# A change to a kernel

A Trainium2 kernel in raw Bass. Each change is traced through the code before it is run; then its result is given, and at the end why.

## The inputs

From the reference program:

~~~python
kernel_name = 'mk_adj_preln_d4_adj_r2_604ab9'
~~~

The reference program's inputs, by name, type and shape:

~~~text
x: float32 [4096, 128]
adj: float32 [4096, 4096]
L0_gnn_W: float32 [128, 128]
L0_gnn_b: float32 [128]
L0_gnn_gamma: float32 [128]
L0_gnn_beta: float32 [128]
L1_gnn_W: float32 [128, 128]
L1_gnn_b: float32 [128]
L2_gnn_W: float32 [128, 128]
L2_gnn_B: float32 [128]
L2_gnn_mu: float32 [1]
L2_gnn_sigma: float32 [1]
L3_gnn_weight: float32 [128, 128]
L3_gnn_bias: float32 [128]
~~~

## The kernel

This version passes the check below. Parts that the changes do not touch are left out, as marked.

~~~python
import concourse.bass as bass
from concourse import mybir
from contextlib import ExitStack
P = 128
N = 4096
PANEL = 512
NP = N // PANEL
B = PANEL // P
NBLK = N // P
TILE_SLOTS = 9
S_SLOTS = 3
KEEP_AT, USE_AT = (0, 2, 3, 5), (-8, -6, -5, -4)
ONES_AHEAD = 2
KEPT_LOAD_AHEAD = 9
Y_SLOTS = 2
MAIN_BANKS, CHAIN_BANKS, SMALL_BANKS = 3, 2, 3
ROW_SUMS_BANK = ("main", 1)
IN, L0, L1A, L1B, L2, L3 = "input", 0, 1, 2, 3, 4
LN_EPS = 1e-5
BN_EPS = 1e-5
DEG_EPS = 1e-6
TINY = 1e-18
CUTOFF = 0.5
LAST_ROW_AFTER = (L0, 0, 4)
X_PAIR_BEHIND_VISIT = {NP - 1: 1, 2 * NP - 1: 2, 4 * NP - 1: 3}
FIRST_ROW = ("norm 0 norm 1", "scale 0 transpose 0", "scale 1 support 0", "transpose 1 support 1", "", "", "", "")
INPUT_ORDERS = {0: ("norm",), 4: ("scale", "transpose"), 5: ("support",)}
LN_SLOTS = 8
KEPT = ("x..x..x.",
# ... lines 30 to 33 left out
        "xx...xxx",
        "x..xx..x",
        "x..x...x")
HOLD = 7
def kept_in_dram(i, j):
    return KEPT[i][j] == "x"
def early_layer0(i, j):
    return j == i + 1 and i < 3
STAGES = {
    IN: [(0, "norm"), (0, "scale"), (0, "transpose"), (0, "support")],
    "batch_norm": [(0, "bn_apply"), (2, "untranspose"), (2, "norm"), (3, "scale")],
    L1A: [(2, "dense")],
    L1B: [(1, "dense"), (2, "norm"), (4, "transpose"), (6, "support")],
# ... lines 47 to 49 left out
MAKES = {("batch_norm", "scale"): (L1A, 2), (L1A, "dense"): (L1B, 2),
         (L1B, "support"): (L2, 2), (L2, "norm"): (L3, 1)}
def sweeps():
    up = range(NP)
    fresh_last = lambda i, rest: [*range(i - 1), *rest, *range(max(i - 1, 0), i)]
    rows = [(i, j, False, j <= i or early_layer0(i, j)) for i in up
            for j in ([0] if i == 1 else []) + fresh_last(i, range(NP - 1, i, -1))[:7 if i != 1 else 6] + [i]]
    l0 = [(i, j, True, False) for i in up for j in range(i + 1, NP) if not early_layer0(i, j)]
    l1a = [(i, j, True, False) for j in up for i in (0, 1)] + [(1, 0, False, True)]
    l1a += [(i, j, True, j < i) for i in range(2, NP) for j in fresh_last(i, range(i, NP))]
    turn = [(1, 1), (2, 2), (0, 0), (1, 0), (2, 1), (2, 0)]
    turn += [(i, j) for i in range(3, NP) for j in fresh_last(i, [i])]
    l1b = [(NP - 1 - i, NP - 1 - j, True, j < i) for i, j in turn]
    l2 = [(i, j, True, j < i) for i, j in turn]
    l3 = [(i, j, True, False) for i in up for j in range(i, NP)]
    return [(None, L0, rows), (L0, None, l0), (L1A, L1B, l1a), (L1B, L2, l1b), (L2, L3, l2), (L3, None, l3)]
class Step:
    def __init__(self, kind, layer=None, i=0, j=0, visit=None, k=None, e=None, bank=None, bank_uses=0, bank_free=None,
                 first=False, last=False, operand=None, products=0, ready=None, stages=None,
                 norm=None, ev=None, ev_free=0, rows=None, rows_free=0, ht=None, ht_free=0, ht_e=None,
                 support=None, diag_free=0, chain_count=0, main_count=0, n=None):
        self.kind, self.layer = kind, layer
        self.i, self.j, self.visit = i, j, visit
        self.k = k
        self.e, self.bank, self.bank_uses = e, bank, bank_uses
        self.bank_free = bank_free
        self.first, self.last = first, last
        self.operand, self.ready = operand, ready
        self.products, self.stages = products, stages
        self.norm = norm
        self.ev, self.ev_free = ev, ev_free
        self.rows, self.rows_free = rows, rows_free
        self.ht, self.ht_free, self.ht_e = ht, ht_free, ht_e
        self.support = support
        self.diag_free = diag_free
        self.chain_count, self.main_count = chain_count, main_count
        self.n = n
class Planner:
    def __init__(self):
        self.steps, self.visits = [], []
        self.tick = 0
        self.count = dict.fromkeys(["product", "main", "chain", "small", "norm", "first_norms", "result", "biased"], 0)
        self.readers = {"ev": [], "rows": [], "ht": []}
        self.open = []
        self.late = []
        self.made_by, self.due, self.made = {}, {}, {}
        self.silu_norms = []
        self.row_adds, self.row_visit = 0, None
        self.groups, self.bank_user = {}, {}
        self.size = {}
    def emit(self, kind, **fields):
        self.steps.append(Step(kind, **fields))
        return self.steps[-1]
    def small(self, kind, **fields):
        e = self.count["small"]
        self.count["small"] += 1
        return self.emit(kind, e=e, bank=e % SMALL_BANKS, bank_uses=e // SMALL_BANKS, **fields)
    def take(self, buffer):
        readers = self.readers[buffer]
        readers.append(None)
        n = len(readers) - 1
        return {buffer: n, buffer + "_free": readers[n - 2] + 1 if n >= 2 else 0}
    def stage(self, panel):
        _, what = panel.stages.pop(0)
        layer, i = panel.layer, panel.i
# ... lines 115 to 125 left out
                s.silu_free = self.silu_norms[s.silu - 2] + 1 if s.silu >= 2 else 0
                self.silu_norms.append(None)
            if layer == L3:
                s.result, s.bias3 = self.count["result"], self.made["bias3"]
                self.count["result"] += 1
        elif what == "untranspose":
            panel.e = self.small("untranspose", layer=layer, i=i, ev=panel.ev, ready=panel.ready).e
            self.readers["ev"][panel.ev] = panel.e
        elif what == "bn_apply":
            ev = self.take("ev")
            panel.ev, panel.ready = ev["ev"], ("bn_applied", i + 1)
            self.emit("bn_apply", i=i, **ev)
        elif what == "norm":
            s = self.emit("norm", layer=layer, i=i, norm=self.count["norm"], rows=None, e=None)
            self.count["norm"] += 1
            if layer == L1B:
                half = self.take("rows")
                panel.rows, s.rows, s.rows_free = half["rows"], half["rows"], half["rows_free"]
            if layer in ("batch_norm", L2):
                s.e = panel.e
            if layer == L1B:
                s.silu, s.biased = panel.silu, panel.biased
                self.silu_norms[s.silu] = s.norm
            panel.norm = s.norm
            made_by = ("norm", s.norm)
        elif what == "scale":
            s = self.emit("scale", layer=layer, i=i, norm=panel.norm)
# ... lines 153 to 168 left out
        if (layer, what) in MAKES:
# ... lines 170 to 172 left out
    def begin(self, layer, i, start, **fields):
        panel = Step("panel", layer=layer, i=i, stages=[(start + d, w) for d, w in STAGES[layer]], **fields)
        self.open.append(panel)
        return panel
# ... lines 177 to 179 left out
        def run(orders):
            words = orders.split()
            while words:
                what, i = words.pop(0), int(words.pop(0))
                if what == "product":
                    j = int(words.pop(0))
                    self.product(visit_of[i, j], L0, i, j, "chain")
                elif what == "degree_row":
                    self.made["degree_row", i] = self.small("degree_row", i=i).e
                else:
                    assert inputs[i].stages[0][1] == what, (what, i)
                    self.stage(inputs[i])
# ... lines 192 to 222 left out
    def run_due(self):
        for panel in self.open:
            while panel.stages and panel.stages[0][0] <= self.tick:
                self.stage(panel)
        self.open = [p for p in self.open if p.stages]
        ready = [t for t in self.late if self.due.get((t[1], t[3]), 1 << 30) <= self.tick]
        kept = [t for t in self.late if t[0] <= len(self.visits) - (HOLD)]
        if kept or ready:
            for t in ready + [t for t in kept if t not in ready]:
                self.late.remove(t)
                self.product(*t, "chain")
            self.run_due()
    def take_until(self, made, what):
        while what not in made:
            self.stage(next(panel for panel in self.open if panel.stages))
    def need(self, layer, j):
        self.take_until(self.made_by, (layer, j))
    def product(self, v, layer, i, j, kind):
        self.need(layer, j)
        key = (kind, layer, i)
        if key not in self.groups:
            taken = [g.bank for g in self.groups.values()]
            free = [(kind, b) for b in range(MAIN_BANKS if kind == "main" else CHAIN_BANKS)]
            if kind == "chain" and layer == L0:
                free += [("main", MAIN_BANKS - 1)]
            free = [b for b in free if b not in taken]
            bank = min(free, key=lambda b: (b[0] != kind, self.bank_user.get(b, (kind, 0))[1]))
            self.groups[key] = Step("group", bank=bank, products=0, bank_free=self.bank_user.get(bank, (kind, 0)))
        g = self.groups[key]
        g.products += 1
        last = g.products == self.size[key]
        k = self.count["product"]
        self.emit("product", k=k, visit=v, layer=layer, i=i, j=j, bank=g.bank, first=g.products == 1,
                  last=last, bank_free=g.bank_free, operand=self.made_by[layer, j])
        self.count["product"] += 1
        self.tick += 1
        if not last:
            return
        del self.groups[key]
        n = self.count[kind]
        self.count[kind] += 1
        self.bank_user[g.bank] = (kind, n + 1)
        if kind == "chain":
            self.emit("chain_evacuate", layer=layer, i=i, bank=g.bank, k=k, main_count=self.count["main"])
            self.made["partial", layer, i] = n + 1
            if (layer, i) == (L0, NP - 1):
                self.take_until(self.made, ("degree_row", i))
                self.emit("layer0_evacuate", i=i, chain_count=n + 1, e=self.made["degree_row", i])
        elif layer == L0:
            self.take_until(self.made, ("degree_row", i))
            self.emit("layer0_evacuate", i=i, bank=g.bank, k=k, chain_count=self.made["partial", layer, i],
                      e=self.made["degree_row", i])
        else:
            ev = self.take("ev")
            self.emit("main_evacuate", layer=layer, i=i, bank=g.bank, k=k,
                      chain_count=self.made.get(("partial", layer, i), 0), **ev)
            self.begin(layer, i, self.tick, ready=("main", n), **ev)
# ... lines 280 to 284 left out
        seeds, masks, freed, before = [], [], [], 0
# ... lines 286 to 288 left out
        def place(k, order, step):
            at.setdefault(k, []).append((order, step))
# ... lines 291 to 341 left out
        first, last = {}, {}
# ... lines 343 to 377 left out
            steps += [Step("load", visit=v) for v in loads.get(t, [])]
        self.steps = steps
    def run(self):
        all_sweeps = sweeps()
        for main, chain, tiles in all_sweeps:
            for i, _, m, ch in tiles:
                for key, on in ((("main", main, i), m), (("chain", chain, i), ch)):
                    self.size[key] = self.size.get(key, 0) + on
        for n, (main, chain, tiles) in enumerate(all_sweeps):
            if main == L1A:
                self.layer0_visits = len(self.visits)
            if chain == L0:
                self.first_sweep(tiles)
# ... lines 391 to 399 left out
            for i, j, m, ch in tiles:
                if (main, i, j) == (L0, 2, NP - 1):
                    self.emit("layer3_degrees")
                v = len(self.visits)
                self.visits.append(Step("visit", i=i, j=j))
                if m:
                    self.product(v, main, i, j, "main")
                if (main, i, j) == LAST_ROW_AFTER:
                    self.made["degree_row", NP - 1] = self.small("degree_row", i=NP - 1).e
                    self.product(self.last_row, L0, NP - 1, NP - 1, "chain")
                if ch:
                    if self.due.get((chain, j), 1 << 30) <= self.tick:
                        self.product(v, chain, i, j, "chain")
# ... lines 413 to 421 left out
def graph_layers_kernel(nc, x_in, adj_in, w0, b0, gamma, beta, w1, b1, w2, b2, mu, sigma, w3, b3, out):
    fp32, bf16 = mybir.dt.float32, mybir.dt.bfloat16
    ACT = mybir.ActivationFunctionType
    ALU = mybir.AluOpType
    steps, visits = Planner().run()
    with ExitStack() as ctx:
        def sb(name, shape):
            return ctx.enter_context(nc.sbuf_tensor(name, shape, fp32))
        def sem(name):
            return ctx.enter_context(nc.semaphore(name))
        kept = nc.dram_tensor("kept_weights", [NP, NP, P, B, PANEL], fp32, kind="Internal").ap()
# ... lines 433 to 437 left out
        partial = sb("partial", [P, NP, PANEL])
        row_acc = recips
        degree_rows = weights[:, 0:2].rearrange("p s b n -> p (s b) n")
        operand_of = {L0: operands[1], L1A: operands[0], L1B: operands[1], L2: operands[0], L3: operands[1]}
        support0 = operands[0]
        sums_t = sb("sums_t", [P, 2, PANEL])
# ... lines 444 to 451 left out
        col_vec = sb("col_vec", [P, 2])
        radial_in = sb("radial_in", [1, 2])
        radial = sb("radial", [P, 5])
        ident = sb("ident", [P, P])
# ... lines 456 to 458 left out
        minus_half = sb("minus_half", [P, NBLK])
# ... lines 460 to 464 left out
        ln_stats = sb("ln_stats", [P, B, 6])
        ln_mv = sb("ln_mv", [P, B, 2])
        ln_var = sb("ln_var", [P, LN_SLOTS, B])
        ln_negmean = sb("ln_negmean", [P, LN_SLOTS, B])
        ln_rstd = sb("ln_rstd", [P, LN_SLOTS, B])
        ln_scale = sb("ln_scale", [P, B])
        ln_shift = sb("ln_shift", [P, LN_SLOTS, B])
        bn_stats = sb("bn_stats", [P, NP, 6])
        bn_mv = sb("bn_mv", [P, 2])
        bn_var = sb("bn_var", [P, 1])
        bn_rstd = sb("bn_rstd", [P, 1])
        bn_affine = sb("bn_affine", [P, 3])
        def psum(name):
            return ctx.enter_context(nc.psum_tensor(name, [P, PANEL], fp32))
        banks = {("main", b): psum(f"main_{b}") for b in range(MAIN_BANKS)}
        banks.update({("chain", b): psum(f"chain_{b}") for b in range(CHAIN_BANKS)})
        small = [psum(f"small_{b}") for b in range(SMALL_BANKS)]
        row_sums = banks[ROW_SUMS_BANK][:, 0:NBLK]
        def by_block(ap):
            return ap.rearrange("p (b n) -> p b n", b=B)
# ... lines 485 to 487 left out
        consts_loaded = sem("consts_loaded")
# ... lines 489 to 493 left out
        products_done = sem("products_done")
        small_done = sem("small_done")
        small_taken = [sem(f"small_taken_{b}") for b in range(SMALL_BANKS)]
        main_taken = sem("main_taken")
        chain_taken = sem("chain_taken")
        rows_added = sem("rows_added")
        folds_done = sem("folds_done")
        sums_read = sem("sums_read")
        blocks_added = sem("blocks_added")
        layer0_out = sem("layer0_out")
        bn_applied = sem("bn_applied")
        normed = sem("normed")
        variance_ready = sem("variance_ready")
        rstd_ready = sem("rstd_ready")
        shift_ready = sem("shift_ready")
        degree_ready = sem("degree_ready")
        operand0_ready = sem("operand0_ready")
        diag_ready = sem("diag_ready")
# ... lines 512 to 515 left out
        bn_affine_ready = sem("bn_affine_ready")
# ... lines 517 to 526 left out
        dve_order = sem("dve_order")
        def on_all(v):
            return v.rearrange("(a n) -> a n", a=1).broadcast_to([P, P])
# ... lines 530 to 535 left out
        CONSTS_LOADED = 16 * len(consts)
        CONSTS_MADE = 4
        def wait_loaded(engine, v):
            engine.wait_ge(tile_loaded[visits[v].slot], 16 * visits[v].turn)
        def tile_of(v):
            slot = visits[v].slot
            return tiles[:, slot, :, :] if slot < TILE_SLOTS else weights[:, S_SLOTS - 1, :, :]
        def wait_taken(engine, e):
            engine.wait_ge(small_taken[e % SMALL_BANKS], e // SMALL_BANKS + 1)
        def wait_slot_free(engine, free):
            if free is None:
                return
            if free[0] == "stored":
                engine.wait_ge(weights_stored[free[1]], 16 * free[2])
            else:
                engine.wait_ge(products_done, free[1])
        def wait_weights(engine, ready):
            if ready[0] == "loaded":
                engine.wait_ge(weights_loaded[ready[1]], 16 * ready[2])
            else:
                engine.wait_ge(weights_masked, ready[1])
                if ready[2]:
                    engine.wait_ge(diagonal_cleared, ready[2])
        block = ctx.enter_context(nc.Block())
        @block.sync
        def _(sp):
            def load_x(pair):
                pair_blocks = slice(2 * B * pair, 2 * B * pair + 2 * B)
                sp.dma_start(x[:, pair_blocks, :], x_in[:, pair_blocks, :]).then_inc(x_loaded[pair], 16)
            load_x(0)
            for s in steps:
                if s.kind == "load":
                    v = visits[s.visit]
                    if v.before is not None:
                        old = visits[v.before]
                        if old.k:
                            sp.wait_ge(products_done, old.k)
                        if old.added:
                            sp.wait_ge(rows_added, old.added)
                        if old.radial:
                            sp.wait_ge(weights_masked, old.radial)
                    sp.dma_start(tile_of(s.visit), adj_in[v.i, v.j, :, :, :]).then_inc(tile_loaded[v.slot], 16)
                    if s.visit in X_PAIR_BEHIND_VISIT:
                        load_x(X_PAIR_BEHIND_VISIT[s.visit])
                elif s.kind == "radial_load":
                    sp.wait_ge(weights_stored[s.stored[0]], 16 * s.stored[1])
                    wait_slot_free(sp, s.free)
                    sp.dma_start(weights[:, s.n % S_SLOTS, :, :], kept[s.i, s.j, :, :, :])\
                        .then_inc(weights_loaded[s.n % S_SLOTS], 16)
        @block.gpsimd
        def _(pool):
            nc.gpsimd.memset(ident[:, :], 0.0).then_inc(zeroed, 1)
            nc.gpsimd.memset(ones[:, :], 1.0).then_inc(consts_made, 1)
            nc.gpsimd.memset(tiny[:, :], TINY).then_inc(consts_made, 1)
            nc.gpsimd.memset(minus_half[:, :], -0.5).then_inc(consts_made, 1)
            pool.wait_ge(zeroed, 1)
            nc.gpsimd.affine_select(out=ident[:, :], in_=ident[:, :], compare_op=ALU.not_equal, fill=1.0, base=0,
                                    pattern=[[-1, P]], channel_multiplier=1).then_inc(consts_made, 1)
            pool.wait_ge(consts_made, CONSTS_MADE)
            pool.wait_ge(first_consts_loaded, 32)
            for s in steps:
                if s.kind == "support" and s.layer == IN:
                    wait_taken(pool, s.e)
                    support = support0[:, B * s.i:B * s.i + B, :]
                    nc.gpsimd.tensor_tensor(support, support, bias_rows[:, 2, :].unsqueeze(1).broadcast_to([P, B, P]), ALU.add)\
                        .then_inc(support0_biased, 1)
                elif s.kind == "norm":
                    h = s.norm % LN_SLOTS
                    pool.wait_ge(variance_ready, s.norm + 1)
                    nc.gpsimd.tensor_tensor(ln_rstd[:, h, :], ln_var[:, h, :], minus_half[:, 0:B], ALU.pow)\
                        .then_inc(rstd_ready, 1)
                    if s.layer in (IN, "batch_norm"):
                        pool.wait_ge(rstd_ready, s.norm + 1)
                        nc.gpsimd.tensor_tensor(ln_shift[:, h, :], ln_negmean[:, h, :], ln_rstd[:, h, :], ALU.mult)\
                            .then_inc(shift_ready, 1)
                elif s.kind == "degrees":
                    blocks = slice(B * s.i, B * s.i + B)
                    pool.wait_ge(sums_read, s.i + 1)
                    nc.gpsimd.tensor_tensor(d0[:, blocks], deg_in[:, blocks], minus_half[:, 0:B], ALU.pow)\
                        .then_inc(degree_ready, 1)
                elif s.kind == "layer3_degrees":
                    pool.wait_ge(degree3_in_ready, 1)
                    nc.gpsimd.tensor_tensor(d3[:, :], deg3_in[:, 0, :], minus_half[:, :], ALU.pow)\
                        .then_inc(degree3_raw, 1)
                elif s.kind == "batch_norm":
                    pool.wait_ge(bn_variance_ready, 1)
                    nc.gpsimd.tensor_tensor(bn_rstd[:, :], bn_var[:, :], minus_half[:, 0:1], ALU.pow)\
                        .then_inc(bn_rstd_ready, 1)
                elif s.kind == "radial_mask" and s.i == s.j:
                    pool.wait_ge(weights_masked, s.ready[1])
                    w = weights[:, s.n % S_SLOTS, :, :]
                    nc.gpsimd.affine_select(out=w, in_=w, compare_op=ALU.not_equal, fill=0.0, base=0,
                                            pattern=[[-P, B], [1, PANEL]], channel_multiplier=-1)\
                        .then_inc(diagonal_cleared, 1)
        @block.scalar
        def _(act):
            order = [0]
            def then(ins):
                order[0] += 1
                ins.then_inc(act_order, 1)
                act.wait_ge(act_order, order[0])
# ... lines 637 to 642 left out
            for s in steps:
# ... lines 644 to 660 left out
                elif s.kind == "degrees":
# ... lines 662 to 669 left out
                    if s.diag_free:
                        act.wait_ge(small_done, s.diag_free)
                    for b in range(B):
                        last = nc.scalar.activation(diag[:, s.i % 2, b, :], ident[:, :], ACT.Copy,
                                                    scale=d0[:, B * s.i + b:B * s.i + b + 1])
                    last.then_inc(diag_ready, 1)
                elif s.kind == "degree_row":
                    nc.scalar.activation(degree_rows[:, s.i, :], small[s.bank][:, :], ACT.Copy)\
                        .then_inc(small_taken[s.bank], 1)
                elif s.kind == "scale":
                    h = s.norm % LN_SLOTS
                    act.wait_ge(shift_ready, s.first_norms + 1)
                    if s.layer == IN and s.rows_free:
                        act.wait_ge(small_done, s.rows_free)
                    for b in range(B):
                        to = rows[:, s.rows % 2, b, :] if s.layer == IN else operand_of[L1A][:, B * s.i + b, :]
                        last = nc.scalar.activation(to, x[:, B * s.i + b, :], ACT.Relu, scale=ln_rstd[:, h, b:b + 1],
                                                    bias=ln_shift[:, h, b:b + 1])
                    last.then_inc(normed, 1)
                elif s.kind == "bn_apply":
                    act.wait_ge(bn_affine_ready, 1)
                    if s.ev_free:
                        act.wait_ge(small_done, s.ev_free)
                    nc.scalar.activation(sums_t[:, s.ev % 2, :], partial[:, s.i, :], ACT.Relu,
                                         scale=bn_affine[:, 0:1], bias=bn_affine[:, 2:3]).then_inc(bn_applied, 1)
                elif s.kind == "dense" and s.layer == L1A:
                    silu_table = True
                    wait_taken(act, s.e)
                    to = operand_of[L1B][:, blocks, :]
                    nc.scalar.activation(to, to, ACT.Silu).then_inc(activated, 1)
                elif s.kind == "dense" and s.layer == L1B:
                    silu_table = True
                    wait_taken(act, s.e)
                    to = silu[:, s.silu % 2, :, :]
                    nc.scalar.activation(to, to, ACT.Silu).then_inc(activated, 1)
                elif s.kind == "dense" and s.layer == L3:
                    wait_taken(act, s.e)
                    act.dma_start(out[PANEL * s.i:PANEL * s.i + PANEL, :].rearrange("(b p) f -> p b f", p=P),
                                  scratch[:, s.result % 2, :, :]).then_inc(stored[s.result % 2], 16)
# ... lines 709 to 728 left out
                elif s.kind == "radial_store":
                    wait_weights(act, s.ready)
                    act.dma_start(kept[s.i, s.j, :, :, :], weights[:, s.n % S_SLOTS, :, :])\
                        .then_inc(weights_stored[s.n % S_SLOTS], 16)
            act.wait_ge(stored[0], 16 * (NP // 2))
            act.wait_ge(stored[1], 16 * (NP // 2))
        @block.vector
        def _(dve):
            order = [0]
            def then(ins):
                order[0] += 1
                ins.then_inc(dve_order, 1)
                dve.wait_ge(dve_order, order[0])
            def over_blocks(ap):
                return ap.unsqueeze(2).broadcast_to([P, B, P])
            def layer_norm(s, to):
                h = s.norm % LN_SLOTS
                xs = x[:, B * s.i:B * s.i + B, :]
                for b in range(B):
                    last = nc.vector.bn_stats(ln_stats[:, b, :], xs[:, b, :])
                then(last)
                for b in range(B):
                    last = nc.vector.bn_aggr(ln_mv[:, b, :], ln_stats[:, b, :])
                then(last)
                if s.layer in (IN, "batch_norm"):
                    if s.norm >= LN_SLOTS:
                        dve.wait_ge(normed, s.norm - LN_SLOTS + 1)
                    then(nc.vector.tensor_scalar(ln_negmean[:, h, :], ln_mv[:, :, 0], -1.0, None, ALU.mult))
                    nc.vector.tensor_scalar(ln_var[:, h, :], ln_mv[:, :, 1], LN_EPS, None, ALU.add)\
                        .then_inc(variance_ready, 1)
                    return
                nc.vector.tensor_scalar(ln_var[:, h, :], ln_mv[:, :, 1], LN_EPS, None, ALU.add)\
                    .then_inc(variance_ready, 1)
                then(nc.vector.tensor_tensor(scratch[:, s.norm % 2, :, :], xs, over_blocks(ln_mv[:, :, 0]), ALU.subtract))
                dve.wait_ge(rstd_ready, s.norm + 1)
                scale = ln_rstd[:, h, :]
                if s.layer == L2:
                    then(nc.vector.tensor_tensor(ln_scale[:, :], scale, d3[:, B * s.i:B * s.i + B], ALU.mult))
                    scale = ln_scale[:, :]
                nc.vector.scalar_tensor_tensor(out=to, in0=scratch[:, s.norm % 2, :, :], scalar=0.0, in1=over_blocks(scale),
                                               op0=ALU.max, op1=ALU.mult).then_inc(normed, 1)
            def add_bias(to, s, n):
                dve.wait_ge(small_done, s.e + 1)
                return nc.vector.tensor_tensor(to, by_block(small[s.bank][:, :]),
                                               bias_rows[:, n, :].unsqueeze(1).broadcast_to([P, B, P]), ALU.add)
            dve.wait_ge(consts_made, CONSTS_MADE)
            for s in steps:
# ... lines 776 to 792 left out
                elif s.kind == "layer3_degrees":
# ... lines 794 to 797 left out
                        .then_inc(degree3_in_ready, 1)
                    dve.wait_ge(degree3_raw, 1)
                    then(nc.vector.tensor_tensor(d3[:, :], d3[:, :], deg3_in[:, 1, :], ALU.mult))
                    dve.wait_ge(consts_loaded, CONSTS_LOADED)
                elif s.kind == "layer0_evacuate":
                    part = partial[:, s.i, :]
                    dve.wait_ge(chain_taken, s.chain_count)
                    if s.k is not None:
                        dve.wait_ge(products_done, s.k + 1)
                        nc.vector.tensor_tensor(part, banks[s.bank][:, :], part, ALU.add)\
                            .then_inc(main_taken, 1)
                        dve.wait_ge(main_taken, s.i + 1)
                    wait_taken(dve, s.e)
                    then(nc.vector.tensor_tensor(part, part, degree_rows[:, s.i, :], ALU.mult))
                    nc.vector.bn_stats(bn_stats[:, s.i, :], part).then_inc(layer0_out, 1)
                elif s.kind == "batch_norm":
                    dve.wait_ge(layer0_out, NP)
                    then(nc.vector.bn_aggr(bn_mv[:, :], bn_stats[:, :, :].rearrange("p n s -> p (n s)")))
                    nc.vector.tensor_scalar(bn_var[:, :], bn_mv[:, 1:2], BN_EPS, None, ALU.add)\
                        .then_inc(bn_variance_ready, 1)
                    dve.wait_ge(bn_rstd_ready, 1)
                    dve.wait_ge(consts_loaded, CONSTS_LOADED)
                    then(nc.vector.tensor_tensor(bn_affine[:, 0:1], bn_rstd[:, :], col_vec[:, 0:1], ALU.mult))
                    then(nc.vector.tensor_tensor(bn_affine[:, 1:2], bn_mv[:, 0:1], bn_affine[:, 0:1], ALU.mult))
                    nc.vector.tensor_tensor(bn_affine[:, 2:3], col_vec[:, 1:2], bn_affine[:, 1:2], ALU.subtract)\
                        .then_inc(bn_affine_ready, 1)
                    dve.wait_ge(small_done, s.e + 1)
                    then(nc.vector.tensor_copy(radial[:, 0:2], small[s.bank][:, P:P + 2]))
                    then(nc.vector.reciprocal(radial[:, 2:3], radial[:, 0:1]))
                    then(nc.vector.tensor_scalar(radial[:, 3:4], radial[:, 1:2], radial[:, 1:2], -2.0, ALU.mult, ALU.mult))
                    nc.vector.reciprocal(radial[:, 4:5], radial[:, 3:4]).then_inc(radial_ready, 1)
                    nc.vector.tensor_copy(bias3[:, :], small[s.bank][:, 0:P]).then_inc(small_taken[s.bank], 1)
                elif s.kind == "main_evacuate":
                    dve.wait_ge(products_done, s.k + 1)
                    if s.ev_free:
                        dve.wait_ge(small_done, s.ev_free)
                    to = sums_t[:, s.ev % 2, :]
                    if s.chain_count:
                        dve.wait_ge(chain_taken, s.chain_count)
                        nc.vector.tensor_tensor(to, banks[s.bank][:, :], partial[:, s.i, :], ALU.add)\
                            .then_inc(main_taken, 1)
                    else:
                        nc.vector.tensor_copy(to, banks[s.bank][:, :]).then_inc(main_taken, 1)
                elif s.kind == "norm":
                    xs = x[:, blocks, :]
                    if s.layer == IN and s.i % 2 == 0:
                        dve.wait_ge(x_loaded[s.i // 2], 16)
                    if s.e is not None:
                        dve.wait_ge(small_done, s.e + 1)
                        nc.vector.tensor_tensor(xs, xs, by_block(small[s.e % SMALL_BANKS][:, :]), ALU.add)\
                            .then_inc(small_taken[s.e % SMALL_BANKS], 1)
                        wait_taken(dve, s.e)
                    if s.layer == L1B:
                        dve.wait_ge(activated, s.biased + 1)
                        then(nc.vector.tensor_tensor(xs, xs, silu[:, s.silu % 2, :, :], ALU.add))
                    if s.layer == L1B:
                        if s.rows_free:
                            dve.wait_ge(small_done, s.rows_free)
                        layer_norm(s, rows[:, s.rows % 2, :, :])
                    elif s.layer == L2:
# ... lines 858 to 902 left out
        def _(pe):
            def wait_operand(made_by):
                what, n = made_by
                if what == "small":
                    wait_taken(pe, n)
                elif what == "activated":
                    pe.wait_ge(activated, n + 1)
                elif what == "norm":
                    pe.wait_ge(normed, n + 1)
            def wait_sums(ready):
                what, n = ready
                if what == "main":
                    pe.wait_ge(main_taken, n + 1)
                else:
                    pe.wait_ge(bn_applied, n)
            pe.wait_ge(consts_made, CONSTS_MADE)
            pe.wait_ge(first_consts_loaded, 32)
            for s in steps:
                if s.bank_uses:
                    pe.wait_ge(small_taken[s.bank], s.bank_uses)
                if s.kind == "product":
                    if s.layer == L2:
                        wait_weights(pe, s.ready)
                        moving = weights[:, s.n % S_SLOTS, :, :]
                    else:
                        wait_loaded(pe, s.visit)
                        moving = tile_of(s.visit)
                    if s.layer == L3 and s.i == s.j:
                        pe.wait_ge(ones_added, B * s.ones)
                    wait_operand(s.operand)
                    group, evacuations = s.bank_free
                    if s.first and s.bank == ROW_SUMS_BANK:
                        pe.wait_ge(sums_read, NP)
                    if s.first and evacuations:
                        pe.wait_ge(main_taken if group == "main" else chain_taken, evacuations)
                    bank = banks[s.bank]
                    for b in range(B):
                        if s.layer == L0:
                            pe.wait_ge(operand0_ready, B * s.operand[1] + b + 1)
                        last = nc.tensor.matmul(bank[:, :], operand_of[s.layer][:, B * s.j + b, :], moving[:, b, :],
                                                start=s.first and b == 0, stop=s.last and b == B - 1)
                    last.then_inc(products_done, 1)
                elif s.kind == "dense":
                    wait_sums(s.ready)
                    for b in range(B):
                        last = nc.tensor.matmul(small[s.bank][:, b * P:b * P + P],
                                                sums_t[:, s.ev % 2, b * P:b * P + P],
                                                w_sb[:, 3 if s.layer == L3 else 1, :], start=True, stop=True)
                    last.then_inc(small_done, 1)
                elif s.kind == "untranspose":
                    wait_sums(s.ready)
                    for b in range(B):
                        last = nc.tensor.transpose(small[s.bank][:, b * P:b * P + P],
                                                   sums_t[:, s.ev % 2, b * P:b * P + P], ident[:, :])
                    last.then_inc(small_done, 1)
                elif s.kind == "transpose":
                    pe.wait_ge(normed, s.norm + 1)
                    for b in range(B):
                        last = nc.tensor.transpose(small[s.bank][:, b * P:b * P + P], rows[:, s.rows % 2, b, :],
                                                   ident[:, :])
                    last.then_inc(small_done, 1)
                elif s.kind == "support":
                    w = 0 if s.layer == IN else 2
                    wait_taken(pe, s.ht_e)
                    for b in range(B):
                        last = nc.tensor.matmul(small[s.bank][:, b * P:b * P + P],
# ... lines 969 to 987 left out
_INS = ["x", "adj", "L0_gnn_W", "L0_gnn_b", "L0_gnn_gamma", "L0_gnn_beta", "L1_gnn_W", "L1_gnn_b", "L2_gnn_W",
        "L2_gnn_B", "L2_gnn_mu", "L2_gnn_sigma", "L3_gnn_weight", "L3_gnn_bias"]
_OUTS = [((4096, 128), "float32")]
def kernel(**inputs):
# ... lines 992 to 997 left out
    for name in _INS:
# ... lines 999 to 1004 left out
        args.append(nc.dram_tensor(f"in_{name}_dram", a.shape, _mybir.dt.from_np(a.dtype), kind="ExternalInput").ap())
    for i, (shape, dtype) in enumerate(_OUTS):
        dt = _mybir.dt.from_np(_np.dtype(dtype))
        args.append(nc.dram_tensor(f"out_{i}_dram", shape, dt, kind="ExternalOutput").ap())
# ... lines 1009 to 1013 left out
~~~

## The check

Each version is built for the chip and then run in the instruction-level simulator with its race detector on. The run must end, and the outputs must be finite and agree with the reference within bounds. A version can fail by a data race, a semaphore race, a deadlock, NaN or inf, wrong values, a read of memory that it has not written, or a refusal by the build. The simulator fills memory that was never written with NaN and refuses most reads of bytes that still belong to an earlier tile.

## Change 1, to the kernel above

~~~diff
--- before.py
+++ after.py
@@ -37,6 +37,8 @@
 HOLD = 7
 def kept_in_dram(i, j):
     return KEPT[i][j] == "x"
+def held_to_the_end(i):
+    return i == NP - 2
 def early_layer0(i, j):
     return j == i + 1 and i < 3
 STAGES = {
@@ -84,6 +86,7 @@
         self.diag_free = diag_free
         self.chain_count, self.main_count = chain_count, main_count
         self.n = n
+        self.held = False
 class Planner:
     def __init__(self):
         self.steps, self.visits = [], []
@@ -262,7 +265,10 @@
         n = self.count[kind]
         self.count[kind] += 1
         self.bank_user[g.bank] = (kind, n + 1)
-        if kind == "chain":
+        if kind == "chain" and layer == L0 and held_to_the_end(i):
+            s = self.emit("layer0_evacuate", i=i, bank=g.bank, k=k, chain_count=n + 1, e=self.made["degree_row", i])
+            s.held = True
+        elif kind == "chain":
             self.emit("chain_evacuate", layer=layer, i=i, bank=g.bank, k=k, main_count=self.count["main"])
             self.made["partial", layer, i] = n + 1
             if (layer, i) == (L0, NP - 1):
@@ -381,7 +387,8 @@
         all_sweeps = sweeps()
         for main, chain, tiles in all_sweeps:
             for i, _, m, ch in tiles:
-                for key, on in ((("main", main, i), m), (("chain", chain, i), ch)):
+                held = main == L0 and held_to_the_end(i)
+                for key, on in ((("main", main, i), m and not held), (("chain", chain, i), ch), (("chain", L0, i), held)):
                     self.size[key] = self.size.get(key, 0) + on
         for n, (main, chain, tiles) in enumerate(all_sweeps):
             if main == L1A:
@@ -403,7 +410,7 @@
                 v = len(self.visits)
                 self.visits.append(Step("visit", i=i, j=j))
                 if m:
-                    self.product(v, main, i, j, "main")
+                    self.product(v, main, i, j, "chain" if main == L0 and held_to_the_end(i) else "main")
                 if (main, i, j) == LAST_ROW_AFTER:
                     self.made["degree_row", NP - 1] = self.small("degree_row", i=NP - 1).e
                     self.product(self.last_row, L0, NP - 1, NP - 1, "chain")
@@ -502,6 +509,12 @@
         blocks_added = sem("blocks_added")
         layer0_out = sem("layer0_out")
         bn_applied = sem("bn_applied")
+        first_applied = sem("first_applied")
+        first_untransposed = sem("first_untransposed")
+        first_variance = sem("first_variance")
+        first_rstd = sem("first_rstd")
+        first_shift = sem("first_shift")
+        first_scaled = sem("first_scaled")
         normed = sem("normed")
         variance_ready = sem("variance_ready")
         rstd_ready = sem("rstd_ready")
@@ -556,6 +569,9 @@
                 engine.wait_ge(weights_masked, ready[1])
                 if ready[2]:
                     engine.wait_ge(diagonal_cleared, ready[2])
+        def first_half_first(s):
+            return s.layer == "batch_norm" and s.i == 0
+        HALF = B // 2
         block = ctx.enter_context(nc.Block())
         @block.sync
         def _(sp):
@@ -601,6 +617,20 @@
                         .then_inc(support0_biased, 1)
                 elif s.kind == "norm":
                     h = s.norm % LN_SLOTS
+                    if first_half_first(s):
+                        pool.wait_ge(first_variance, 1)
+                        nc.gpsimd.tensor_tensor(ln_rstd[:, h, 0:HALF], ln_var[:, h, 0:HALF], minus_half[:, 0:HALF], ALU.pow)\
+                            .then_inc(first_rstd, 1)
+                        pool.wait_ge(first_rstd, 1)
+                        nc.gpsimd.tensor_tensor(ln_shift[:, h, 0:HALF], ln_negmean[:, h, 0:HALF], ln_rstd[:, h, 0:HALF],
+                                                ALU.mult).then_inc(first_shift, 1)
+                        pool.wait_ge(variance_ready, s.norm + 1)
+                        nc.gpsimd.tensor_tensor(ln_rstd[:, h, HALF:B], ln_var[:, h, HALF:B], minus_half[:, 0:HALF], ALU.pow)\
+                            .then_inc(rstd_ready, 1)
+                        pool.wait_ge(rstd_ready, s.norm + 1)
+                        nc.gpsimd.tensor_tensor(ln_shift[:, h, HALF:B], ln_negmean[:, h, HALF:B], ln_rstd[:, h, HALF:B],
+                                                ALU.mult).then_inc(shift_ready, 1)
+                        continue
                     pool.wait_ge(variance_ready, s.norm + 1)
                     nc.gpsimd.tensor_tensor(ln_rstd[:, h, :], ln_var[:, h, :], minus_half[:, 0:B], ALU.pow)\
                         .then_inc(rstd_ready, 1)
@@ -678,10 +708,15 @@
                         .then_inc(small_taken[s.bank], 1)
                 elif s.kind == "scale":
                     h = s.norm % LN_SLOTS
+                    if first_half_first(s):
+                        act.wait_ge(first_shift, 1)
+                        for b in range(HALF):
+                            nc.scalar.activation(operand_of[L1A][:, b, :], x[:, b, :], ACT.Relu, scale=ln_rstd[:, h, b:b + 1],
+                                                 bias=ln_shift[:, h, b:b + 1]).then_inc(first_scaled, 1)
                     act.wait_ge(shift_ready, s.first_norms + 1)
                     if s.layer == IN and s.rows_free:
                         act.wait_ge(small_done, s.rows_free)
-                    for b in range(B):
+                    for b in range(HALF if first_half_first(s) else 0, B):
                         to = rows[:, s.rows % 2, b, :] if s.layer == IN else operand_of[L1A][:, B * s.i + b, :]
                         last = nc.scalar.activation(to, x[:, B * s.i + b, :], ACT.Relu, scale=ln_rstd[:, h, b:b + 1],
                                                     bias=ln_shift[:, h, b:b + 1])
@@ -690,8 +725,14 @@
                     act.wait_ge(bn_affine_ready, 1)
                     if s.ev_free:
                         act.wait_ge(small_done, s.ev_free)
-                    nc.scalar.activation(sums_t[:, s.ev % 2, :], partial[:, s.i, :], ACT.Relu,
-                                         scale=bn_affine[:, 0:1], bias=bn_affine[:, 2:3]).then_inc(bn_applied, 1)
+                    if s.i == 0:
+                        nc.scalar.activation(sums_t[:, s.ev % 2, 0:HALF * P], partial[:, s.i, 0:HALF * P], ACT.Relu,
+                                             scale=bn_affine[:, 0:1], bias=bn_affine[:, 2:3]).then_inc(first_applied, 1)
+                        nc.scalar.activation(sums_t[:, s.ev % 2, HALF * P:PANEL], partial[:, s.i, HALF * P:PANEL], ACT.Relu,
+                                             scale=bn_affine[:, 0:1], bias=bn_affine[:, 2:3]).then_inc(bn_applied, 1)
+                    else:
+                        nc.scalar.activation(sums_t[:, s.ev % 2, :], partial[:, s.i, :], ACT.Relu,
+                                             scale=bn_affine[:, 0:1], bias=bn_affine[:, 2:3]).then_inc(bn_applied, 1)
                 elif s.kind == "dense" and s.layer == L1A:
                     silu_table = True
                     wait_taken(act, s.e)
@@ -741,6 +782,27 @@
                 dve.wait_ge(dve_order, order[0])
             def over_blocks(ap):
                 return ap.unsqueeze(2).broadcast_to([P, B, P])
+            def first_panel_by_halves(s):
+                h = s.norm % LN_SLOTS
+                for half, arrived, count, signal in ((slice(0, HALF), first_untransposed, 1, first_variance),
+                                                     (slice(HALF, B), small_done, s.e + 1, variance_ready)):
+                    xs = x[:, half, :]
+                    dve.wait_ge(arrived, count)
+                    from_psum = by_block(small[s.e % SMALL_BANKS][:, :])[:, half, :]
+                    last = nc.vector.tensor_tensor(xs, xs, from_psum, ALU.add)
+                    if half.stop == B:
+                        last.then_inc(small_taken[s.e % SMALL_BANKS], 1)
+                        wait_taken(dve, s.e)
+                    else:
+                        then(last)
+                    for b in range(half.start, half.stop):
+                        last = nc.vector.bn_stats(ln_stats[:, b, :], x[:, b, :])
+                    then(last)
+                    for b in range(half.start, half.stop):
+                        last = nc.vector.bn_aggr(ln_mv[:, b, :], ln_stats[:, b, :])
+                    then(last)
+                    nc.vector.tensor_scalar(ln_negmean[:, h, half], ln_mv[:, half, 0], -1.0, None, ALU.mult)
+                    nc.vector.tensor_scalar(ln_var[:, h, half], ln_mv[:, half, 1], LN_EPS, None, ALU.add).then_inc(signal, 1)
             def layer_norm(s, to):
                 h = s.norm % LN_SLOTS
                 xs = x[:, B * s.i:B * s.i + B, :]
@@ -801,26 +863,33 @@
                     dve.wait_ge(consts_loaded, CONSTS_LOADED)
                 elif s.kind == "layer0_evacuate":
                     part = partial[:, s.i, :]
-                    dve.wait_ge(chain_taken, s.chain_count)
-                    if s.k is not None:
+                    if s.held:
+                        wait_taken(dve, s.e)
                         dve.wait_ge(products_done, s.k + 1)
-                        nc.vector.tensor_tensor(part, banks[s.bank][:, :], part, ALU.add)\
-                            .then_inc(main_taken, 1)
-                        dve.wait_ge(main_taken, s.i + 1)
-                    wait_taken(dve, s.e)
-                    then(nc.vector.tensor_tensor(part, part, degree_rows[:, s.i, :], ALU.mult))
+                        nc.vector.tensor_tensor(part, banks[s.bank][:, :], degree_rows[:, s.i, :], ALU.mult)\
+                            .then_inc(chain_taken, 1)
+                        dve.wait_ge(chain_taken, s.chain_count)
+                    else:
+                        dve.wait_ge(chain_taken, s.chain_count)
+                        if s.k is not None:
+                            dve.wait_ge(products_done, s.k + 1)
+                            nc.vector.tensor_tensor(part, banks[s.bank][:, :], part, ALU.add)\
+                                .then_inc(main_taken, 1)
+                            dve.wait_ge(main_taken, s.i + 1)
+                        wait_taken(dve, s.e)
+                        then(nc.vector.tensor_tensor(part, part, degree_rows[:, s.i, :], ALU.mult))
                     nc.vector.bn_stats(bn_stats[:, s.i, :], part).then_inc(layer0_out, 1)
                 elif s.kind == "batch_norm":
                     dve.wait_ge(layer0_out, NP)
                     then(nc.vector.bn_aggr(bn_mv[:, :], bn_stats[:, :, :].rearrange("p n s -> p (n s)")))
                     nc.vector.tensor_scalar(bn_var[:, :], bn_mv[:, 1:2], BN_EPS, None, ALU.add)\
                         .then_inc(bn_variance_ready, 1)
+                    dve.wait_ge(consts_loaded, CONSTS_LOADED)
+                    then(nc.vector.tensor_scalar(bn_affine[:, 1:2], bn_mv[:, 0:1], col_vec[:, 0:1], -1.0, ALU.mult, ALU.mult))
                     dve.wait_ge(bn_rstd_ready, 1)
-                    dve.wait_ge(consts_loaded, CONSTS_LOADED)
-                    then(nc.vector.tensor_tensor(bn_affine[:, 0:1], bn_rstd[:, :], col_vec[:, 0:1], ALU.mult))
-                    then(nc.vector.tensor_tensor(bn_affine[:, 1:2], bn_mv[:, 0:1], bn_affine[:, 0:1], ALU.mult))
-                    nc.vector.tensor_tensor(bn_affine[:, 2:3], col_vec[:, 1:2], bn_affine[:, 1:2], ALU.subtract)\
-                        .then_inc(bn_affine_ready, 1)
+                    nc.vector.tensor_tensor(bn_affine[:, 0:1], bn_rstd[:, :], col_vec[:, 0:1], ALU.mult)
+                    nc.vector.tensor_scalar(bn_affine[:, 2:3], bn_affine[:, 1:2], bn_rstd[:, :], col_vec[:, 1:2],
+                                            ALU.mult, ALU.add).then_inc(bn_affine_ready, 1)
                     dve.wait_ge(small_done, s.e + 1)
                     then(nc.vector.tensor_copy(radial[:, 0:2], small[s.bank][:, P:P + 2]))
                     then(nc.vector.reciprocal(radial[:, 2:3], radial[:, 0:1]))
@@ -842,6 +911,11 @@
                     xs = x[:, blocks, :]
                     if s.layer == IN and s.i % 2 == 0:
                         dve.wait_ge(x_loaded[s.i // 2], 16)
+                    if first_half_first(s):
+                        if s.norm >= LN_SLOTS:
+                            dve.wait_ge(normed, s.norm - LN_SLOTS + 1)
+                        first_panel_by_halves(s)
+                        continue
                     if s.e is not None:
                         dve.wait_ge(small_done, s.e + 1)
                         nc.vector.tensor_tensor(xs, xs, by_block(small[s.e % SMALL_BANKS][:, :]), ALU.add)\
@@ -929,7 +1003,9 @@
                         moving = tile_of(s.visit)
                     if s.layer == L3 and s.i == s.j:
                         pe.wait_ge(ones_added, B * s.ones)
-                    wait_operand(s.operand)
+                    by_half = s.layer == L1A and s.first and s.i == s.j == 0
+                    if not by_half:
+                        wait_operand(s.operand)
                     group, evacuations = s.bank_free
                     if s.first and s.bank == ROW_SUMS_BANK:
                         pe.wait_ge(sums_read, NP)
@@ -939,6 +1015,10 @@
                     for b in range(B):
                         if s.layer == L0:
                             pe.wait_ge(operand0_ready, B * s.operand[1] + b + 1)
+                        if by_half and b < HALF:
+                            pe.wait_ge(first_scaled, b + 1)
+                        elif by_half and b == HALF:
+                            wait_operand(s.operand)
                         last = nc.tensor.matmul(bank[:, :], operand_of[s.layer][:, B * s.j + b, :], moving[:, b, :],
                                                 start=s.first and b == 0, stop=s.last and b == B - 1)
                     last.then_inc(products_done, 1)
@@ -950,8 +1030,14 @@
                                                 w_sb[:, 3 if s.layer == L3 else 1, :], start=True, stop=True)
                     last.then_inc(small_done, 1)
                 elif s.kind == "untranspose":
+                    if first_half_first(s):
+                        pe.wait_ge(first_applied, 1)
+                        for b in range(HALF):
+                            last = nc.tensor.transpose(small[s.bank][:, b * P:b * P + P],
+                                                       sums_t[:, s.ev % 2, b * P:b * P + P], ident[:, :])
+                        last.then_inc(first_untransposed, 1)
                     wait_sums(s.ready)
-                    for b in range(B):
+                    for b in range(HALF if first_half_first(s) else 0, B):
                         last = nc.tensor.transpose(small[s.bank][:, b * P:b * P + P],
                                                    sums_t[:, s.ev % 2, b * P:b * P + P], ident[:, :])
                     last.then_inc(small_done, 1)
~~~

### Trace

**Step 1, hunks.**
- `held_to_the_end(i)` is true for i = 6. `Step` gains `held`.
- `product`: a finished ("chain", L0, 6) group now emits a held `layer0_evacuate` and no `chain_evacuate`.
- `run`: group sizes change, and product (6,7) of the L0 sweep becomes a chain product.
- Six new semaphores: `first_applied`, `first_untransposed`, `first_variance`, `first_rstd`, `first_shift`, `first_scaled`. `HALF` = 2.
- GpSimd norm, ScalarE scale and `bn_apply`: panel 0 of "batch_norm" goes in two halves (`ln_rstd`, `ln_shift`, `operands[0]`, `sums_t`).
- VectorE: `first_panel_by_halves` (small bank, `x`, `ln_stats`, `ln_mv`), the held evacuation (`partial`, `chain_taken`), and reordered `bn_affine` arithmetic.
- TensorE: the first L1A product waits by block, and the first untranspose is split in the small bank.

**Step 2, sizes of group (L0, 6).** Do the products add up? The rows sweep gives chain tiles with j <= 6, seven of them. The l0 sweep holds (6,7) only, since `early_layer0` needs i < 3. `held` adds 1 to ("chain", L0, 6), making 8, and `m and not held` leaves ("main", L0, 6) at 0. The product at (6,7) passes kind "chain", finds the open key, and reaches `g.products == 8`. The sizes agree.

**Step 3, banks while it is open.** Rows 6 and 7 are the last chain rows of L0, and L0 chains may use chain 0, chain 1 and main 2. After the sweep only rows 6 and 7 are held. L0 main groups open one at a time in order of i, and `b not in taken` excludes a held main 2. The exact order inside `first_sweep` is left out, so a fourth group open at once cannot be excluded in print, but nothing printed opens one.

**Step 4, counts.** Main groups of L0 are now i = 0..5, counts 1..6, and each waits `main_taken, s.i + 1`, at most 6. The held path increments no `main_taken`, and `count["main"]` is not raised for it, so later `ready=("main", n)` values match. Chain groups: rows 0..5 and 7 give 1..7, held gives n = 7, `chain_count` = 8. VectorE already passed `dve.wait_ge(chain_taken, s.chain_count)` with 7 for row 7 at `LAST_ROW_AFTER`, before the held step in its own stream. So the increment to 8 cannot come early, whichever engine does the left-out `chain_evacuate`. Later chain evacuations depend on batch norm, hence on `layer0_out` reaching 8. No semaphore race here.

**Step 5, held evacuation operands.** It waits for the degree row (`wait_taken`) and `products_done`, then multiplies one PSUM input by one SBUF input into `partial[:, 6]`, legal for VectorE. The wait on `chain_taken` 8 orders the `bn_stats` read. `self.made["degree_row", i]` is read without `take_until`; rows 0 to 6 come through orders whose list is left out. By the end of the l0 sweep the entry is expected, but that is unseen.

**Step 6, `bn_affine`.** Is the value the same? Column 1 becomes -mean·gamma, ordered by `then`. Column 2 becomes column 1·rstd + beta, equal to beta - mean·gamma·rstd. Both pointer scalars are fp32 [P,1]. `bn_rstd` is covered by `bn_rstd_ready`, `col_vec` by the `CONSTS_LOADED` wait placed above its first read. Column 0 has no increment of its own; the increment on column 2's instruction follows it in the VectorE queue, which the Trainium skill's PSUM and TensorE pages call strict FIFO, and the loops that use `last.then_inc` rest on the same. The value is right.

**Step 7, `bn_apply` and scale halves.** ScalarE writes `sums_t` columns 0:256 with `first_applied` 1, then 256:512 with `bn_applied` 1. Panel 0 has `ready=("bn_applied", 1)`, which matches. GpSimd: `first_variance` 1, pow on slots 0:2, wait `first_rstd`, multiply, `first_shift` 1. Second half: `variance_ready`, `rstd_ready`, `shift_ready`, each once, so later counts stay. ScalarE reads `x` blocks 0 and 1 after `first_shift`, and those were written under `then(last)`. Its operand slots 0 and 1 overwrite `support0`, whose last reader is an L0 product finished before `layer0_out` reached 8.

**Step 8, first L1A product.** `by_half` holds for (0,0) only. b = 0 waits `first_scaled` 1, b = 1 waits 2, b = 2 waits `normed` through `wait_operand`, and b = 3 needs no more. Each block is covered. The scale step is emitted before the product, so no circular wait appears.

**Step 9, first untranspose against its reader.** TensorE waits `first_applied`, issues transposes b = 0 and 1 into columns 0:256 of `small[s.bank]`, and increments `first_untransposed`. Its next action is `wait_sums(s.ready)`, that is `bn_applied` >= 1, which is ScalarE's work only. Then b = 2 and 3 write columns 256:512 of the same [P, 512] fp32 tensor: 2 KiB, one bank, all four quadrants.

VectorE meanwhile does `dve.wait_ge(arrived, count)` with `first_untransposed` 1 and runs `tensor_tensor(xs, xs, from_psum, ALU.add)`, reading columns 0:256 of that bank. Does anything order this read with transposes 2 and 3? Its completion increments `dve_order`, on which TensorE does not wait. `small_taken` is incremented in the second half only. `bn_applied` 1 comes from the second ScalarE activation, which waits for nothing from VectorE after `bn_affine_ready`. No edge in either direction exists.

The columns are disjoint, so bytes are not shared. The Trainium skill's PSUM page, however, says a TensorE write and a VectorE read in one bank and quadrant at once raise a collision even at disjoint columns, and that the guard must be by bank and quadrant. The timing makes overlap likely: the second activation ends soon after the first, so transposes 2 and 3 fall about when the first add starts.

**Step 10, the other half.** The second add waits `small_done, s.e + 1`, after all four transposes, and frees the bank with `small_taken`. Later users wait on it. The window is only the first add.

**Step 11, deadlock.** VectorE stalls on `small_done` between halves; TensorE needs only ScalarE's `bn_applied` there, and ScalarE's activations precede its wait on `first_shift`. GpSimd's `first_*` waits follow VectorE's first half. No cycle.

**Step 12, weighing.** The planner counts, arithmetic and halves of `x` hold up. The unguarded pair is VectorE's read of columns 0:256 beside TensorE's writes to columns 256:512 of one small bank, with no ordering in any schedule. The forecast is a PSUM bank conflict, reported as a data race. The remaining doubt is whether the detector works by bank or only by bytes; by bytes, the version would be expected to pass.

Verdict before the run: it fails with a data race (chance of passing: 42 in 100).

### Result

The version failed with a data race.

~~~text
PsumBankConflict: PSUM bank conflict (core 0): DVE READ(small_1) and the earlier PE WRITE(small_1) both use PSUM bank 6, partitions 0-31, and nothing orders them: the earlier instruction is PE instruction #366 and engine DVE is only synchronized with PE instructions through #364.
Prior Instruction I-4341 :  PE Matmult out=[dt.float32@small_1_set+384:[[512, 128], [1, 128]]] in=[dt.float32@ident_set:[[128, 128], [1, 128]], dt.float32@sums_t_set+384:[[1024, 128], [1, 128]]] start_tensor_calc=True stop_tensor_calc=True is_transpose=True tile_size=(128, 128) tile_position=(0, 0)  update:S[small_done]++1
Current Instruction I-2411 : DVE TensorTensor wait:S[first_untransposed]>=1 out=[dt.float32@x_set:[[4096, 128], [1, 256]]] in=[dt.float32@x_set:[[4096, 128], [1, 256]], dt.float32@small_1_set:[[512, 128], [1, 256]]] op=AluOpType.add  update:S[dve_order]++1
~~~

## Trying a fix

Step 9 found it: DVE I-2411 reads small_1 after first_untransposed while PE I-4341, the b = 3 transpose at +384, writes that bank. A repair must order transposes b = 2 and 3 after the first add; a DVE-to-PE semaphore does so and keeps the halves.

~~~diff
--- before.py
+++ after.py
@@ -516,4 +516,5 @@
         first_shift = sem("first_shift")
         first_scaled = sem("first_scaled")
+        first_added = sem("first_added")
         normed = sem("normed")
         variance_ready = sem("variance_ready")
@@ -795,5 +796,6 @@
                         wait_taken(dve, s.e)
                     else:
-                        then(last)
+                        last.then_inc(first_added, 1)
+                        dve.wait_ge(first_added, 1)
                     for b in range(half.start, half.stop):
                         last = nc.vector.bn_stats(ln_stats[:, b, :], x[:, b, :])
@@ -1037,4 +1039,5 @@
                                                        sums_t[:, s.ev % 2, b * P:b * P + P], ident[:, :])
                         last.then_inc(first_untransposed, 1)
+                        pe.wait_ge(first_added, 1)
                     wait_sums(s.ready)
                     for b in range(HALF if first_half_first(s) else 0, B):
~~~

The add completes before TensorE starts b = 2, and small_done still guards the second read, so the bank has one user at a time. The new risk is a deadlock: TensorE now waits at untranspose for VectorE's norm step. Both stages share tick 2 and are emitted consecutively, so a blocking VectorE step between them is unlikely. Later halves, not reached in the failed run, may hide another fault. Chance of passing: 85 in 100.

The patched version passed the check.

The run confirms that the wait on `first_added` orders transposes b = 2 and 3 after the first add, with no deadlock; the patched version was not run on a chip. The patch cures the fault and keeps the halves, but gives up overlap of that add with those transposes. A second small bank for one half would keep it, so the word "must" in the try is too strong: ordering the transposes after the add is one repair, and a separate bank is another. That the two stages stay consecutive rested partly on left-out lines that rebuild `steps`.

## Why change 1 failed

Deciding rule, from the message and the Trainium skill's PSUM page: accesses by two engines are guarded by bank and quadrant, so disjoint columns do not help. The starting kernel was protected by a single `small_done` after all four transposes, awaited as `s.e + 1`.

A chip would be harmed when the accesses overlap: the PSUM page measured a TensorE write with a VectorE read colliding at disjoint columns, with error 1004 and mostly wrong read data. This kernel on a chip: not run.

The trace in hindsight. The forecast of the trace was right, by the right cause, and step 9 decided it.

Step 7 is false in one clause: `support0`, "whose last reader is an L0 product". Products of L0 read `operand_of[L0]`, which is `operands[1]`, while `support0 = operands[0]`; the step that turns one into the other is in left-out lines.

The result settles step 12's doubt: the detector works by bank and partition group, not only by bytes. Steps 3 and 5 rested on left-out lines of `first_sweep`, for the open groups and the degree rows. The patched version keeps those planner changes and passes the check.

To carry over. When a multi-instruction PSUM write is split so that a reader on another engine starts after the first part, check that the remaining writes go to another bank or quadrant, or are ordered with that read; disjoint columns are not enough.
